# First version: raw five-engine kernel for conditional projection, top-1 LoRA feed-forward and residual, with split fp32r matmuls and hand-placed semaphores

A Trainium2 kernel in raw Bass, reviewed for correctness before it was run.

## The reference

~~~python
import numpy as np
import jax
import jax.numpy as jnp
def _softmax(x, axis=-1):
    return jax.nn.softmax(x, axis=axis)
def _gelu(x):
    return jax.nn.gelu(x, approximate=True)
def _silu(x):
    return jax.nn.silu(x)
def _sigmoid(x):
    return jax.nn.sigmoid(x)
def _layernorm(x, axis=-1, eps=1e-05):
    m = jnp.mean(x, axis=axis, keepdims=True)
    v = jnp.var(x, axis=axis, keepdims=True)
    return (x - m) / jnp.sqrt(v + eps)
def _scatter_add(tgt, idx, src, axis=0):
    return tgt.at[idx].add(src)
def _segment_sum(src, seg, n):
    return jax.ops.segment_sum(src, seg, n)
kernel_name = 'mk_adaln_ffn_d1_seqx_r4_cbbf86'
def setup_inputs(seed: int=0):
    np.random.seed(seed)
    _w = jnp.asarray
    def _rec_inputs():
        import jax
        import jax.numpy as jnp
        _rk = jax.random.key(seed)
        x = -7.109e-05 + 0.9999 * jax.random.normal(jax.random.fold_in(_rk, 1), (64, 64, 1024), jnp.float32)
        _lenS = 64 - jax.random.randint(jax.random.fold_in(_rk, 7), (64,), 0, max(1, 64 // 4) + 1, jnp.int32)
        _lenS2 = 64 - jax.random.randint(jax.random.fold_in(_rk, 8), (64,), 0, max(1, 64 // 4) + 1, jnp.int32)
        itok_B_0_15 = jax.random.randint(jax.random.fold_in(_rk, 11), (64,), 0, 16, jnp.int32)
        return (x, itok_B_0_15)
    x, itok_B_0_15 = _rec_inputs()
    def _L0_cond_setup():
        import jax, jax.numpy as jnp
        import numpy as np
        B, C, T = (64, 64, 1024)
        S, D = (16, 64)
        key = jax.random.key(seed)
        k1, k2, k3 = jax.random.split(key, 3)
        x = jax.random.normal(k1, (B, C, T), dtype=jnp.float32)
        condition = jax.random.randint(k2, (B,), 0, S, dtype=jnp.int64)
        bound = float(np.sqrt(6.0 / C))
        weights = jax.random.uniform(k3, (S, C, D), dtype=jnp.float32, minval=-bound, maxval=bound)
        return {'x': x, 'condition': condition, 'weights': weights}
    _L0_cond_all = _L0_cond_setup()
    _L0_cond_in = {k: v for k, v in _L0_cond_all.items() if k in ('weights',)}
    del _L0_cond_all
    def _L0_ffn_setup():
        import jax, jax.numpy as jnp
        import numpy as np
        NUM_EXPERTS = 4
        HIDDEN = 1024
        RANK = 8
        ALPHA = 8.0
        SCALE = ALPHA / RANK
        key = jax.random.key(seed)
        ks = jax.random.split(key, 6)
        B, T, H, E, R = (4, 1024, HIDDEN, NUM_EXPERTS, RANK)
        x = jax.random.normal(ks[0], (B, T, H), dtype=jnp.float32)
        W_up = jax.random.normal(ks[1], (H, H), dtype=jnp.float32) / np.sqrt(H)
        gate_w = jax.random.normal(ks[2], (E, H), dtype=jnp.float32) / np.sqrt(H)
        expert_bias = jnp.zeros((E,), dtype=jnp.float32)
        lora_A = jax.random.normal(ks[3], (E, R, H), dtype=jnp.float32) / np.sqrt(H)
        lora_B = jax.random.normal(ks[4], (E, H, R), dtype=jnp.float32) * 0.01
        return {'x': x, 'W_up': W_up, 'gate_w': gate_w, 'expert_bias': expert_bias, 'lora_A': lora_A, 'lora_B': lora_B}
    _L0_ffn_all = _L0_ffn_setup()
    _L0_ffn_in = {k: v for k, v in _L0_ffn_all.items() if k in ('W_up', 'gate_w', 'expert_bias', 'lora_A', 'lora_B')}
    del _L0_ffn_all
    return {'x': x, 'itok_B_0_15': itok_B_0_15, 'L0_cond_weights': _L0_cond_in['weights'], 'L0_ffn_W_up': _L0_ffn_in['W_up'], 'L0_ffn_gate_w': _L0_ffn_in['gate_w'], 'L0_ffn_expert_bias': _L0_ffn_in['expert_bias'], 'L0_ffn_lora_A': _L0_ffn_in['lora_A'], 'L0_ffn_lora_B': _L0_ffn_in['lora_B']}
def reference(x, itok_B_0_15, L0_cond_weights, L0_ffn_W_up, L0_ffn_gate_w, L0_ffn_expert_bias, L0_ffn_lora_A, L0_ffn_lora_B):
    import jax
    import jax.numpy as jnp
    def _L0_cond_ref(x, condition, weights):
        import jax, jax.numpy as jnp
        import numpy as np
        B, C, T = (64, 64, 1024)
        S, D = (16, 64)
        W = weights[condition]
        return jnp.einsum('bct,bcd->bdt', x, W)
    def _L0_ffn_ref(x, W_up, gate_w, expert_bias, lora_A, lora_B):
        import jax, jax.numpy as jnp
        import numpy as np
        NUM_EXPERTS = 4
        HIDDEN = 1024
        RANK = 8
        ALPHA = 8.0
        SCALE = ALPHA / RANK
        B, T, H = x.shape
        E = gate_w.shape[0]
        x_flat = x.reshape(-1, H)
        logits = x_flat @ gate_w.T + expert_bias
        top1 = jnp.argmax(logits, axis=-1)
        one_hot = jax.nn.one_hot(top1, E, dtype=x_flat.dtype)
        base_out = jnp.einsum('bth,oh->bto', x, W_up)
        z = jnp.einsum('nh,erh->ner', x_flat, lora_A)
        d = jnp.einsum('ner,ehr->neh', z, lora_B) * SCALE
        delta = jnp.einsum('neh,ne->nh', d, one_hot)
        return base_out + delta.reshape(B, T, H)
    x = x + _L0_ffn_ref(_L0_cond_ref(x, itok_B_0_15, L0_cond_weights), L0_ffn_W_up, L0_ffn_gate_w, L0_ffn_expert_bias, L0_ffn_lora_A, L0_ffn_lora_B)
    return x
_drawn_inputs = setup_inputs
def setup_inputs(seed=0):
    import zlib
    import numpy as np
    out = dict(_drawn_inputs(seed))
    spreads = {'L0_ffn_expert_bias': (0.0, 0.1)}
    factors = {}
    for name, (base, spread) in spreads.items():
        noise = np.random.default_rng([zlib.crc32(name.encode()), seed]).standard_normal(out[name].shape)
        drawn = base * np.exp(spread * noise) if base else spread * noise
        out[name] = jnp.asarray(drawn.astype(out[name].dtype))
    for name, factor in factors.items():
        out[name] = (out[name] * factor).astype(out[name].dtype)
    return out
~~~

## The kernel

A first version; none has passed the check yet.

The kernel handles the 64 batches as 32 pairs, so that two 64-row batches fill 128 partitions. Each batch of a pair is projected with its selected conditioning matrix into a transposed `y`. That `y` feeds the router and LoRA-A scores, the `w_up` product and a masked LoRA-B product, and the residual is added on the way out. Every fp32 operand is split into a high and a low fp32r part, so fast matmuls keep close to fp32 accuracy. The five engines overlap through double-buffered tiles and counting semaphores, with the first and last four pairs unrolled around a `Fori`.

~~~python
import concourse.bass as bass
from concourse import mybir
from contextlib import ExitStack
def adaln_ffn_kernel(
    nc: bass.Bass,
    x: bass.AP,
    cond_index: bass.AP,
    cond_weights: bass.AP,
    w_up: bass.AP,
    gate_w: bass.AP,
    expert_bias: bass.AP,
    lora_a: bass.AP,
    lora_b: bass.AP,
    out: bass.AP,
):
    fp32 = mybir.dt.float32
    fp32r = mybir.dt.float32r
    i32 = mybir.dt.int32
    ALU = mybir.AluOpType
    ACT = mybir.ActivationFunctionType
    AX = mybir.AxisListType
    B, C, T = x.shape
    S, _, D = cond_weights.shape
    O, _ = w_up.shape
    E, R, _ = lora_a.shape
    P = 128
    PAIRS = B // 2
    KC = T // P
    OC = O // P
    HALF = 512
    HALVES = O // HALF
    OCH = OC // HALVES
    ER = E * R
    GC = E + ER
    UNROLL = 4
    YB = 2
    KB = KC // YB
    ROUTE_STEPS = 8
    assert C == D and 2 * D == P and PAIRS % UNROLL == 0 and PAIRS > 2 * UNROLL
    x_pairs = x.rearrange("(n b) c t -> n (b c) t", b=2)
    out_pairs = out.rearrange("(n b) c t -> n (b c) t", b=2)
    ctx = ExitStack()
    with ctx:
        def sb(name, shape, dt):
            return ctx.enter_context(nc.sbuf_tensor(name, shape, dt))
        def bank(name):
            return ctx.enter_context(nc.psum_tensor(name, [P, HALF], fp32))
        def sem(name):
            return ctx.enter_context(nc.semaphore(name))
        w_up_sb = sb("w_up_sb", [P, OC, T], fp32)
        cond_sb = sb("cond_sb", [P, S, D], fp32)
        router_sb = sb("router_sb", [GC, T], fp32)
        lora_b_sb = sb("lora_b_sb", [P, E, OC, R], fp32)
        bias_sb = sb("bias_sb", [P, GC], fp32)
        index_sb = sb("index_sb", [1, B], i32)
        wh = sb("wh", [P, KC, O], fp32r)
        wl = sb("wl", [P, KC, O], fp32r)
        cond_hl = sb("cond_hl", [P, S, 2, D], fp32r)
        router_hl = sb("router_hl", [P, KC, 2, GC], fp32r)
        lora_b4 = sb("lora_b4", [P, OC, 4, ER], fp32)
        lora_b_hl = sb("lora_b_hl", [P, O], fp32r)
        ident = sb("ident", [P, P], fp32)
        rank_w = sb("rank_w", [P, E], fp32)
        x_sb = sb("x_sb", [P, UNROLL, T], fp32)
        x_hl = sb("x_hl", [P, 2, 2, T], fp32r)
        yh = sb("yh", [P, 2, KC, P], fp32r)
        yl = sb("yl", [P, 2, KC, P], fp32r)
        out_sb = sb("out_sb", [P, 2, O], fp32)
        low_sum = sb("low_sum", [P, GC], fp32)
        scores = sb("scores", [P, GC], fp32)
        best = sb("best", [P, 1], fp32)
        ranks = sb("ranks", [P, E], fp32)
        first = sb("first", [P, 1], fp32)
        z_sel = sb("z_sel", [P, ER], fp32)
        z_parts = sb("z_parts", [P, 4, ER], fp32)
        z_t = sb("z_t", [P, 2, P], fp32r)
        out_ps = [[bank(f"out_ps{s}{h}") for h in range(HALVES)] for s in range(2)]
        y_ps = [bank(f"y_ps{n}") for n in range(YB)]
        score_ps = bank("score_ps")
        z_ps = bank("z_ps")
        ident_zero = sem("ident_zero")
        ident_done = sem("ident_done")
        const_done = sem("const_done")
        bias_zero = sem("bias_zero")
        cond_loaded = sem("cond_loaded")
        index_loaded = sem("index_loaded")
        router_loaded = sem("router_loaded")
        bias_loaded = sem("bias_loaded")
        lora_b_loaded = sem("lora_b_loaded")
        w_up_loaded = [sem(f"w_up_loaded{h}") for h in range(HALVES)]
        x_loaded = [sem(f"x_loaded{s}") for s in range(UNROLL)]
        stored = [sem(f"stored{s}") for s in range(2)]
        cond_high = sem("cond_high")
        cond_low = sem("cond_low")
        router_t = sem("router_t")
        router_high = sem("router_high")
        router_low = sem("router_low")
        lora_b_copied = sem("lora_b_copied")
        lora_b_t = sem("lora_b_t")
        lora_b_high = sem("lora_b_high")
        lora_b_low = sem("lora_b_low")
        w_t = sem("w_t")
        w_high = sem("w_high")
        w_low = sem("w_low")
        x_high = sem("x_high")
        x_low = sem("x_low")
        y_done = sem("y_done")
        y_high = sem("y_high")
        y_low = sem("y_low")
        scored = sem("scored")
        route_step = sem("route_step")
        z_turned = sem("z_turned")
        z_ready = sem("z_ready")
        half_done = sem("half_done")
        half_out = sem("half_out")
        block = ctx.enter_context(nc.Block())
        def in_groups(eng, work):
            for n in range(UNROLL):
                work(n, n, True, False)
            with eng.Fori(1, PAIRS // UNROLL - 1) as group:
                for n in range(UNROLL):
                    work(group * UNROLL + n, n, False, False)
            for n in range(UNROLL):
                work(PAIRS - UNROLL + n, n, False, True)
        @block.sync
        def _(sp):
            sp.dma_start(x_sb[:, 0, :], x_pairs[0]).then_inc(x_loaded[0], 16)
            for h in range(HALVES):
                sp.dma_start(w_up_sb[:, h * OCH:(h + 1) * OCH, :],
                             w_up[h * HALF:(h + 1) * HALF, :].rearrange("(c p) t -> p c t", p=P))\
                  .then_inc(w_up_loaded[h], 16)
            for s in range(1, UNROLL):
                sp.dma_start(x_sb[:, s, :], x_pairs[s]).then_inc(x_loaded[s], 16)
            def turn(p, s, opening, closing):
                sp.wait_ge(half_out, HALVES * p + HALVES)
                sp.dma_start(out_pairs[p], out_sb[:, s % 2, :]).then_inc(stored[s % 2], 16)
                if not closing:
                    sp.dma_start(x_sb[:, s, :], x_pairs[p + UNROLL]).then_inc(x_loaded[s], 16)
            in_groups(sp, turn)
            for s in range(2):
                sp.wait_ge(stored[s], 16 * (PAIRS // 2))
        @block.gpsimd
        def _(pool):
            pool.memset(ident[:, :], 0.0).then_inc(ident_zero, 1)
            pool.memset(bias_sb[:, :], 0.0).then_inc(bias_zero, 1)
            pool.wait_ge(ident_zero, 1)
            pool.affine_select(out=ident[:, :], in_=ident[:, :], compare_op=ALU.not_equal, fill=1.0,
                               base=0, pattern=[[-1, P]], channel_multiplier=1).then_inc(ident_done, 1)
            for e in range(E):
                pool.memset(rank_w[:, e:e + 1], float(E - e)).then_inc(const_done, 1)
        @block.scalar
        def _(act):
            src = cond_weights.rearrange("s c d -> c s d")
            for part in range(2):
                act.dma_start(cond_sb[part * C:(part + 1) * C, :, :], src).then_inc(cond_loaded, 16)
            act.dma_start(index_sb[:, :], cond_index.rearrange("(a n) -> a n", a=1)).then_inc(index_loaded, 16)
            act.dma_start(router_sb[0:E, :], gate_w).then_inc(router_loaded, 16)
            act.dma_start(router_sb[E:GC, :], lora_a.rearrange("e r t -> (e r) t")).then_inc(router_loaded, 16)
            act.dma_start(lora_b_sb[:, :, :, :], lora_b.rearrange("e (p j) r -> p e j r", p=P))\
               .then_inc(lora_b_loaded, 16)
            act.wait_ge(bias_zero, 1)
            act.dma_start(bias_sb[:, 0:E], expert_bias.rearrange("(a n) -> a n", a=1).to_broadcast([P, E]))\
               .then_inc(bias_loaded, 16)
            def split_x(p, s, opening):
                act.wait_ge(x_loaded[s], 16 // UNROLL * (p - s) + 16)
                if not opening or p >= 2:
                    act.wait_ge(y_done, YB * p - YB)
                for b in range(2):
                    rows = slice(b * C, (b + 1) * C)
                    act.activation(x_hl[rows, s % 2, b, :], x_sb[rows, s, :], ACT.Copy).then_inc(x_high, 1)
            def split_y(p, s, opening):
                for n in range(YB):
                    act.wait_ge(y_done, YB * p + n + 1)
                    if n == 0 and (not opening or p >= 2):
                        act.wait_ge(half_done, HALVES * p - HALVES)
                    act.activation(yh[:, s % 2, n * KB:(n + 1) * KB, :], y_ps[n][:, :], ACT.Copy).then_inc(y_high, 1)
            def split_w(h):
                for k in range(KC):
                    n = h * KC + k
                    act.wait_ge(w_t, n + 1)
                    act.activation(wh[:, k, h * HALF:(h + 1) * HALF], out_ps[1][n % 2][:, :], ACT.Copy)\
                       .then_inc(w_high, 1)
            split_x(0, 0, True)
            act.wait_ge(cond_loaded, 32)
            act.activation(cond_hl[:, :, 0, :], cond_sb[:, :, :], ACT.Copy).then_inc(cond_high, 1)
            act.wait_ge(router_t, 1)
            act.activation(router_hl[:, :, 0, :], score_ps[:, 0:KC * GC], ACT.Copy).then_inc(router_high, 1)
            act.wait_ge(lora_b_t, 1)
            for n in range(2):
                j = OC // 2
                act.activation(lora_b_hl[:, :].rearrange("q (p j) -> q j p", j=OC)[:, n * j:(n + 1) * j, :],
                               out_ps[0][n][:, :].rearrange("q (j p) -> q j p", j=j),
                               ACT.Copy).then_inc(lora_b_high, 1)
            split_x(1, 1, True)
            split_y(0, 0, True)
            split_w(0)
            def turn(p, s, opening, closing):
                if opening and s == 0:
                    split_w(1)
                if not closing or s + 2 < UNROLL:
                    split_x(p + 2, (s + 2) % UNROLL, opening)
                act.wait_ge(z_turned, p + 1)
                if not opening or p >= 2:
                    act.wait_ge(half_done, HALVES * p - HALVES)
                act.activation(z_t[:, s % 2, :], z_ps[:, 0:P], ACT.Copy).then_inc(z_ready, 1)
                if not closing or s + 1 < UNROLL:
                    split_y(p + 1, (s + 1) % UNROLL, opening)
            in_groups(act, turn)
        @block.tensor
        def _(pe):
            def load_index(p):
                return [pe.value_load(index_sb[0:1, bass.ds(2 * p + b, 1)], min_val=0, max_val=S - 1)
                        for b in range(2)]
            def make_y(p, s, opening, index):
                pe.wait_ge(x_low, 2 * p + 2)
                if not opening or p >= 1:
                    pe.wait_ge(y_low, YB * p)
                for n in range(YB):
                    for k in range(n * KB, (n + 1) * KB):
                        for b in range(2):
                            at = (k - n * KB) * P + b * D
                            for part in range(2):
                                mm = pe.matmul(y_ps[n][:, at:at + D], x_hl[:, s % 2, b, k * P:(k + 1) * P],
                                               cond_hl[:, index[b], part, :], start=(part == 0), stop=(part == 1))
                    mm.then_inc(y_done, 1)
            def turn_w(h):
                pe.wait_ge(w_up_loaded[h], 16)
                for k in range(KC):
                    n = h * KC + k
                    if n >= 2:
                        pe.wait_ge(w_low, n - 1)
                    for c in range(OCH):
                        mm = pe.transpose(out_ps[1][n % 2][:, c * P:(c + 1) * P],
                                          w_up_sb[:, h * OCH + c, k * P:(k + 1) * P], ident[:, :])
                    mm.then_inc(w_t, 1)
            pe.wait_ge(ident_done, 1)
            pe.wait_ge(router_loaded, 32)
            for k in range(KC):
                mm = pe.transpose(score_ps[:, k * GC:(k + 1) * GC], router_sb[:, k * P:(k + 1) * P],
                                  ident[0:GC, 0:GC])
            mm.then_inc(router_t, 1)
            pe.wait_ge(lora_b_copied, 1)
            for j in range(OC):
                mm = pe.transpose(out_ps[0][j * 2 // OC][:, j % (OC // 2) * P:(j % (OC // 2) + 1) * P],
                                  lora_b4[:, j, :, :].rearrange("p n q -> p (n q)"), ident[:, :])
            mm.then_inc(lora_b_t, 1)
            pe.wait_ge(index_loaded, 16)
            pe.wait_ge(cond_low, 1)
            make_y(0, 0, True, load_index(0))
            turn_w(0)
            def turn(p, s, opening, closing):
                last = closing and s + 1 == UNROLL
                index = None if last else load_index(p + 1)
                pe.wait_ge(y_low, YB * p + YB)
                if opening and p == 0:
                    pe.wait_ge(router_low, 1)
                else:
                    pe.wait_ge(route_step, ROUTE_STEPS * p)
                for k in range(KC):
                    for part, y in enumerate((yh, yl)):
                        mm = pe.matmul(score_ps[:, 0:2 * GC], y[:, s % 2, k, :],
                                       router_hl[:, k, :, :], start=(k == 0 and part == 0),
                                       stop=(k == KC - 1 and part == 1))
                mm.then_inc(scored, 1)
                def base(h):
                    if opening and p == 0:
                        pe.wait_ge(w_low, (h + 1) * KC)
                        if h == 0:
                            pe.wait_ge(lora_b_low, 2)
                    if not opening or p >= 2:
                        pe.wait_ge(half_out, HALVES * (p - 2) + h + 1)
                    cols = slice(h * HALF, (h + 1) * HALF)
                    for k in range(KC):
                        for y, w in ((yh, wh), (yh, wl), (yl, wh)):
                            pe.matmul(out_ps[s % 2][h][:, :], y[:, s % 2, k, :], w[:, k, cols],
                                      start=(k == 0 and w is wh and y is yh), stop=False)
                base(0)
                if opening and s == 0:
                    turn_w(1)
                pe.wait_ge(route_step, ROUTE_STEPS * p + ROUTE_STEPS)
                if not opening or p >= 1:
                    pe.wait_ge(z_ready, p)
                pe.transpose(z_ps[:, 0:P], z_parts[:, :, :].rearrange("p n q -> p (n q)"), ident[:, :])\
                  .then_inc(z_turned, 1)
                if not last:
                    make_y(p + 1, (s + 1) % UNROLL, opening, index)
                base(1)
                pe.wait_ge(z_ready, p + 1)
                for h in range(HALVES):
                    pe.matmul(out_ps[s % 2][h][:, :], z_t[:, s % 2, :], lora_b_hl[:, h * HALF:(h + 1) * HALF],
                              start=False, stop=True).then_inc(half_done, 1)
            in_groups(pe, turn)
        @block.vector
        def _(dve):
            def split_x(p, s, opening):
                for b in range(2):
                    rows, other = slice(b * C, (b + 1) * C), slice((1 - b) * C, (2 - b) * C)
                    dve.wait_ge(x_high, 2 * p + b + 1)
                    dve.tensor_tensor(x_hl[other, s % 2, b, :], x_sb[rows, s, :],
                                      x_hl[rows, s % 2, b, :].bitcast(fp32), ALU.subtract).then_inc(x_low, 1)
            def split_y(p, s):
                for n in range(YB):
                    chunks = slice(n * KB, (n + 1) * KB)
                    dve.wait_ge(y_high, YB * p + n + 1)
                    dve.tensor_tensor(yl[:, s % 2, chunks, :], y_ps[n][:, :],
                                      yh[:, s % 2, chunks, :].bitcast(fp32), ALU.subtract).then_inc(y_low, 1)
            def split_w(h):
                for k in range(KC):
                    n = h * KC + k
                    cols = slice(h * HALF, (h + 1) * HALF)
                    dve.wait_ge(w_high, n + 1)
                    dve.tensor_tensor(wl[:, k, cols], out_ps[1][n % 2][:, :],
                                      wh[:, k, cols].bitcast(fp32), ALU.subtract).then_inc(w_low, 1)
            dve.wait_ge(lora_b_loaded, 16)
            for n in range(4):
                ins = dve.tensor_copy(lora_b4[:, :, n, :].rearrange("p j (e r) -> p j e r", e=E),
                                      lora_b_sb[:, :, :, :].rearrange("p e j r -> p j e r"))
            ins.then_inc(lora_b_copied, 1)
            split_x(0, 0, True)
            dve.wait_ge(cond_high, 1)
            dve.tensor_tensor(cond_hl[:, :, 1, :], cond_sb[:, :, :], cond_hl[:, :, 0, :].bitcast(fp32),
                              ALU.subtract).then_inc(cond_low, 1)
            dve.wait_ge(router_high, 1)
            dve.tensor_tensor(router_hl[:, :, 1, :], score_ps[:, 0:KC * GC].rearrange("p (k c) -> p k c", k=KC),
                              router_hl[:, :, 0, :].bitcast(fp32), ALU.subtract).then_inc(router_low, 1)
            dve.wait_ge(lora_b_high, 2)
            turned = lora_b_hl[:, :].rearrange("q (p j) -> q j p", j=OC)
            for g in (1, 3):
                rows = slice(g * ER, (g + 1) * ER)
                for n in range(2):
                    js = slice(n * OC // 2, (n + 1) * OC // 2)
                    ins = dve.tensor_tensor(turned[rows, js, :],
                                            out_ps[0][n][rows, :].rearrange("q (j p) -> q j p", p=P),
                                            turned[rows, js, :].bitcast(fp32), ALU.subtract)
                ins.then_inc(lora_b_low, 1)
            split_x(1, 1, True)
            split_y(0, 0)
            split_w(0)
            dve.wait_ge(bias_loaded, 16)
            dve.wait_ge(const_done, E)
            def route(p):
                def step(n, ins):
                    ins.then_inc(route_step, 1)
                    dve.wait_ge(route_step, ROUTE_STEPS * p + n)
                dve.wait_ge(scored, p + 1)
                step(1, dve.tensor_tensor(low_sum[:, :], score_ps[:, GC:2 * GC], bias_sb[:, :], ALU.add))
                step(2, dve.tensor_tensor(scores[:, :], score_ps[:, 0:GC], low_sum[:, :], ALU.add))
                step(3, dve.tensor_reduce(best[:, :], scores[:, 0:E], AX.X, ALU.max))
                step(4, dve.scalar_tensor_tensor(out=ranks[:, :], in0=scores[:, 0:E], scalar=best[:, 0:1],
                                                 in1=rank_w[:, :], op0=ALU.is_equal, op1=ALU.mult))
                step(5, dve.tensor_reduce(first[:, :], ranks[:, :], AX.X, ALU.max))
                step(6, dve.scalar_tensor_tensor(
                    out=z_sel[:, :].rearrange("p (e r) -> p e r", e=E),
                    in0=ranks[:, :].unsqueeze(2).to_broadcast([P, E, R]), scalar=first[:, 0:1],
                    in1=scores[:, E:GC].rearrange("p (e r) -> p e r", e=E), op0=ALU.is_equal, op1=ALU.mult))
                twice = z_sel[:, :].unsqueeze(1).to_broadcast([P, 2, ER])
                step(7, dve.tensor_copy(z_parts[:, 0:2, :].bitcast(fp32r), twice))
                dve.tensor_tensor(z_parts[:, 2:4, :], twice, z_parts[:, 0:2, :], ALU.subtract)\
                   .then_inc(route_step, 1)
            def add_x(p, s, opening):
                if not opening or p >= 2:
                    dve.wait_ge(stored[s % 2], 16 // 2 * (p - s % 2))
                for h in range(HALVES):
                    cols = slice(h * HALF, (h + 1) * HALF)
                    dve.wait_ge(half_done, HALVES * p + h + 1)
                    dve.tensor_tensor(out_sb[:, s % 2, cols], out_ps[s % 2][h][:, :], x_sb[:, s, cols],
                                      ALU.add).then_inc(half_out, 1)
            def turn(p, s, opening, closing):
                if not opening or s > 0:
                    add_x(p - 1, (s - 1) % UNROLL, opening)
                route(p)
                if opening and s == 0:
                    split_w(1)
                if not closing or s + 2 < UNROLL:
                    split_x(p + 2, (s + 2) % UNROLL, opening)
                if not closing or s + 1 < UNROLL:
                    split_y(p + 1, (s + 1) % UNROLL)
            in_groups(dve, turn)
            add_x(PAIRS - 1, UNROLL - 1, False)
_INS = ['x', 'itok_B_0_15', 'L0_cond_weights', 'L0_ffn_W_up', 'L0_ffn_gate_w', 'L0_ffn_expert_bias',
        'L0_ffn_lora_A', 'L0_ffn_lora_B']
def kernel(**inputs):
    import numpy as _np
    import concourse.bacc as _bacc
    from concourse import mybir as _mybir
    from concourse.bass_utils import run_bass_kernel_spmd as _run
    nc = _bacc.Bacc("TRN2", target_bir_lowering=False, num_devices=1)
    arrays, args = {}, []
    for name in _INS:
        a = _np.ascontiguousarray(inputs[name])
        arrays[f"in_{name}_dram"] = a
        args.append(nc.dram_tensor(f"in_{name}_dram", a.shape, _mybir.dt.from_np(a.dtype), kind="ExternalInput").ap())
    args.append(nc.dram_tensor("out_dram", inputs['x'].shape, _mybir.dt.float32, kind="ExternalOutput").ap())
    adaln_ffn_kernel(nc, *args)
    r = _run(nc, [arrays], core_ids=[0])
    return r.results[0]["out_dram"]
~~~

## The check

The check is the build for the chip, then a run in the instruction-level simulator with its race detector on. The run must end, and the outputs must be finite and agree with the reference within bounds. The ways it can end:

A. it passes
B. a data race: two accesses to the same memory (SBUF, PSUM or DRAM) that nothing orders, a PSUM bank conflict among them
C. a semaphore race: a wait that different increments can meet, or an increment or clear that is not ordered with a wait and can change what the wait sees
D. deadlock or hang: instructions wait on each other for ever, whether the build finds the cycle, the simulator stops, or the run times out
E. NaN or inf turns up in an output or on the way
F. wrong values: finite, but they differ from the reference by more than the check allows
G. a read of memory that was never written or still holds another tile's data, or an access out of bounds
H. the build refuses the kernel: no space, an operand or instruction that the hardware rules do not allow, or a check of the builder such as low-precision accumulation
I. the chip stops the program with an error

## The review, before the run

**Space.** The SBUF tensors add up to about 187 KB per partition, under the roughly 208 KiB usable. PSUM holds four `out_ps`, two `y_ps`, `score_ps` and `z_ps`: exactly eight banks.

**x path.** Each of the four `x_sb` slots is reloaded after `half_out >= 2p+2`. That follows both `add_x` reads and both `split_x` reads. The wait `16 // UNROLL * (p - s) + 16` gives 16, 32, and so on, with one DMA in flight per semaphore. `x_hl` is rewritten after `y_done >= 2p-2`, which is the end of `make_y(p-2)`. The low half goes to the opposite 64 partitions, and both DVE inputs start in the same quadrant. `cond_sb` is duplicated on both halves, so one 128-row contraction sums high and low.

**y path.** `mm.then_inc(y_done, 1)` sits in the `n` loop, giving two per pair. ACT reads `y_ps[n]`, then DVE reads it through `y_high`. PE returns only after `y_low >= 2p`, so no bank has two users. `yh` and `yl` are reused after `half_done >= 2p-2`, DVE being ordered through `y_high`.

**Weights.** `turn_w` alternates the banks of `out_ps[1]` and waits `w_low >= n-1` for the use two steps earlier. `base(0)` of pair 0 waits for 8 and for `lora_b_low >= 2`; `base(1)` waits for 16. Pair 1 therefore cannot overwrite a transpose still being read. `split_w(1)` writes columns that `base(0)` does not read.

**Routing.** Each dependent DVE step waits on its own `route_step`, a semaphore being one of the cures that the Trainium skill's VectorE page gives for a same-engine read after write. Seven steps plus the final increment make eight. PE overwrites `score_ps` after `8*p`, or after `router_low` for pair 0. DVE overwrites `z_parts` only after `scored` of the next pair, which follows the earlier transpose on PE. `z_ps` is guarded by `z_ready >= p`, and `z_t` by `half_done >= 2p-2`.

**Stores.** `16 // 2 * (p - s % 2)` gives 16 for p=2 and p=3, and 32 for p=4. The final wait is 256, for sixteen stores per slot.

**Deadlock.** In turn 0, PE needs `split_w(1)` from DVE at n=10. DVE reaches it after `route(0)`, which needs only `scored`, already issued before `base(0)`. In steady state, `z_ready` needs ACT's `split_x(p+2)`. That needs `y_done >= 2p+2` and the load released by `add_x(p-2)`, both from an earlier turn. Fori groups 1 to 6 cover pairs 4 to 27; the tail skips `split_x`, `split_y` and index loads past pair 31.

**PSUM groups.** In `y_ps` each start/stop pair closes before the next start, so clearing the bank's bits harms nothing. This matches the zero-region rule in the skill's PSUM page. Groups in `out_ps` stay open across other work, but only in other banks. `start` is true once, at k=0 with `yh` and `wh`.

**Layout and numerics.** `o = p*8+j` is used alike in `lora_b_sb` and `turned`. Row groups hold zh, zh, zl, zl against bh, bl, bh, bl, which is the full product. `rank_w = E - e` picks the first maximum, as argmax does. The LoRA scale is 1. Bias columns beyond E are zeroed before the DMA. Every tile is fully written before it is read.

**Least trust.** The operand forms at build time deserve the least. `act.activation(router_hl[:, :, 0, :], score_ps[:, 0:KC * GC], ...)` pairs an [8,36] output with a flat 288 input. `split_y` on DVE pairs [4,128] with 512, and the score matmul pairs [2,36] with 72. Element counts agree everywhere, but a strict shape comparison would refuse them. The register-indexed moving operand `cond_hl[:, index[b], part, :]`, the register-offset `value_load` and the positional `tensor_reduce` arguments carry the same kind of risk.

A 0.63, B 0.06, C 0.02, D 0.03, E 0.01, F 0.05, G 0.02, H 0.17, I 0.01

Forecast: A.

## The result

The version passed the check.

## Why

The run shown decides only that this version builds, ends, raises no race and meets the bounds. The reasons below are read from the code. Every variant mentioned is not run.

**Weight transposes share two banks with the output.** `turn_w` puts step n in `out_ps[1][n % 2]`. ACT reads it after `w_t`, then DVE after `w_high`. `pe.wait_ge(w_low, n - 1)` makes PE wait for step n-2, the last user of that bank. One less in that wait would let PE write at n=2 with no wait at all, while the bank could still be being read. In pair 0, `pe.wait_ge(w_low, (h + 1) * KC)` asks for 8 before the first half and 16 before the second. The 16 also frees `out_ps[1]` before pair 1 starts its products there.

**`y_ps` and the y tiles.** `mm.then_inc(y_done, 1)` fires twice per pair, once per bank. PE rewrites the banks after `pe.wait_ge(y_low, YB * p)`, and `y_low` follows `y_high`, so both readers are finished. `yh` is rewritten after `half_done` reaches 2p-2, which is the end of pair p-2, the last user of that slot. The `y_done` wait just before it in `split_y` covers the same reuse if matmuls complete in program order, because PE issues `make_y(p)` in turn p-1, after the last matmuls of pair p-2.

**Counts through `Fori`.** `16 // UNROLL * (p - s) + 16` is 16 for the first use of a slot and 32 for the next. `16 // 2 * (p - s % 2)` is 16 for pairs 2 and 3, and 32 for pairs 4 and 5. Each `x_sb` slot has one load in flight and each `out_sb` slot one store. Full counts therefore cannot be met by a later transfer's partial increments.

**No cycle.** In turn 0, PE passes `scored` before `base(0)` and `turn_w(1)`. DVE can therefore finish `route(0)` and reach `split_w(1)`. ACT starts its own `split_w(1)` first in that turn. Had DVE waited at the start of `split_w(1)` for something PE issues after `turn_w(1)`, the start-up would have stopped.

**Routing.** Each `step` waits for its own increment, so no DVE operation reads a predecessor's result early. Seven steps and the last subtract make the eight of `ROUTE_STEPS`. `rank_w` holds 4, 3, 2, 1: the largest marked value is the first maximum, and no winner has rank 0. Ranks starting at 0 would break this: if the last expert won, `first` would be 0 and all four experts would match.

**Split products.** In `x_hl` each batch's high half sits on its own 64 partitions and the low half on the other 64. `cond_hl` holds the weights on both, so the contraction adds them. `z_parts` holds zh, zh, zl, zl. The DVE subtract on groups 1 and 3 leaves bh, bl, bh, bl in `lora_b_hl`, so all four products of high and low parts are formed. The base product drops only `yl` times `wl`.

**Operand forms.** Pairs such as a flat 288-column PSUM slice into `router_hl[:, :, 0, :]` differ in shape but agree in element count. The build accepted them.

**Not settled.** The run does not show how wide the numerical margin is, how near the closest router scores come to a tie, or which of the low halves the bounds really need.

## On a chip

The pass leaves open whether the chip's fp32r rounding stays within the bounds and routes every token alike, and how the five engines' real timing plays out; nothing shown settles either. The code does guard the hazard the VectorE skill page measured on silicon, a dependent DVE operation with no semaphore between, by waiting on `route_step` after each routing step that a later one reads.

## The review in hindsight

The forecast was right. The deciding step was to put numbers to the shared resources: `w_low` 8 and 16 for the two halves in pair 0, `half_done` 2p-2 for slot reuse, 16 and 32 for loads and stores. With that came the walk through turn 0, which found `scored` issued before `base(0)`.

The place it named as least trusted, the operand forms, was a fair choice. Equal element counts were all the code could show, and whether the builder wanted equal shapes was not visible in it. The build settled that.

One weakness is real. "Every tile is fully written before it is read" is stated for all tiles with only the bias columns named beside it. More lines could have been given: `bias_sb` is cleared under `bias_zero` before the DMA to its first four columns, `cond_sb` waits for 32 from two loads, and `router_sb` does the same. The note on `rank_w` also checks the first maximum without saying why ranks must not start at 0, which is what keeps `is_equal` from matching the losers.

## What to carry to other kernels

When start-up work borrows PSUM banks that the main loop uses later, check both the wait for each reuse during start-up and the wait that hands the bank over. For counting semaphores across an unrolled head, a loop and a tail, work out the threshold for the first two uses of each slot and confirm that only one DMA per semaphore is in flight, or that the wait asks for the total. On VectorE, give each dependent operation a wait on its producer, since program order does not make the read safe on the chip.
